# A change to a kernel

A Trainium2 kernel in raw Bass. Each change is traced through the code before it is run; then its result is given, and at the end why.

## The inputs

From the reference program:

~~~python
kernel_name = 'mk_flamingo_gated_d2_seqx_r8_9b3e4b'
~~~

The reference program's inputs, by name, type and shape:

~~~text
x: float32 [16, 128, 256]
ctx_2048: float32 [16, 128, 256]
mask_BxS2_if1: int32 [16, 128]
g_xattn: float32 [2]
g_ffn: float32 [2]
L0_xattn_ln_w: float32 [256]
L0_xattn_ln_b: float32 [256]
L0_xattn_wq: float32 [2048, 256]
L0_xattn_wq_scale: float32 []
L0_xattn_q_in_scale: float32 [256]
L0_xattn_wqx: float32 [2048, 256]
L0_xattn_wqx_scale: float32 []
L0_xattn_qx_in_scale: float32 [256]
L0_xattn_wk: float32 [1024, 256]
L0_xattn_wk_scale: float32 []
L0_xattn_k_in_scale: float32 [256]
L0_xattn_wv: float32 [1024, 256]
L0_xattn_wv_scale: float32 []
L0_xattn_v_in_scale: float32 [256]
L0_xattn_w_kv_x: float32 [2048, 256]
L0_xattn_qln_w: float32 [128]
L0_xattn_qln_b: float32 [128]
L0_xattn_kln_w: float32 [128]
L0_xattn_kln_b: float32 [128]
L0_xattn_qxln_w: float32 [128]
L0_xattn_qxln_b: float32 [128]
L0_xattn_kxln_w: float32 [128]
L0_xattn_kxln_b: float32 [128]
L0_xattn_wproj: float32 [256, 4096]
L0_xattn_proj_w_scale: float32 []
L0_xattn_proj_in_scale: float32 []
L0_xattn_proj_smooth: float32 [4096]
L0_ffn_gate_w: float32 [704, 256]
L0_ffn_up_w: float32 [704, 256]
L0_ffn_down_w: float32 [256, 704]
L0_ffn_gate_s: float32 [704]
L0_ffn_up_s: float32 [704]
L0_ffn_down_s: float32 [256]
L1_xattn_w_q: float32 [256, 256]
L1_xattn_w_k: float32 [64, 256]
L1_xattn_w_v: float32 [64, 256]
L1_xattn_w_o: float32 [256, 256]
L1_xattn_b_o: float32 [256]
L1_ffn_w_gate: float32 [256, 8]
L1_ffn_w1: float32 [8, 256, 1024]
L1_ffn_w2: float32 [8, 1024, 256]
~~~

## The kernel

This version passes the check below. Parts that the changes do not touch are left out, as marked.

~~~python
from contextlib import ExitStack
import numpy as np
import concourse.bass as bass
from concourse import mybir
F32 = mybir.dt.float32
FR = mybir.dt.float32r
BF16 = mybir.dt.bfloat16
I32 = mybir.dt.int32
U32 = mybir.dt.uint32
U16 = mybir.dt.uint16
ALU = mybir.AluOpType
ACT = mybir.ActivationFunctionType
AX = mybir.AxisListType.X
NB = 16
S = 128
H = 256
NT = NB * S
EPS = 1e-5
G = 8
N = G * NB
# ... lines 21 to 25 left out
NI = 6
E = 8
CAP = 256
# ... lines 29 to 32 left out
SC1 = float(1 / np.sqrt(8.0))
# ... lines 34 to 37 left out
    at, n = {}, 0
    for name in SMALL:
        at[name] = n
# ... lines 41 to 44 left out
        self.sem, self.n = sem, 0
    def up(self):
        self.n += 1
        return self.sem, 1
    def at(self):
        return self.sem, self.n
def build(nc, x, xctxT, maskT, maskrow, small, wqT, wqxT, wkT, wvT, wkvT, smooth, wprojT, gateT, upT, downT, downs,
          w1q, w1k, w1v, w1o, bo, wgate, w1, w2, out):
    AT, NSMALL = small_columns()
    ctx = ExitStack()
    with ctx:
        def sem(name):
            return ctx.enter_context(nc.semaphore("s_" + name))
# ... lines 58 to 60 left out
            def sb(name, shape, dt=F32):
                return stack.enter_context(nc.sbuf_tensor(name, shape, dt))
# ... lines 63 to 65 left out
        PA = psum("PA", [128, 1024])
        B1 = psum("B1", [128, 512])
        B2 = psum("B2", [128, 512])
        SS = psum("SS", [128, 512])
        PO = psum("PO", [128, 2, 512])
        PC = psum("PC", [128, 512])
        PT = PC[:, 256:512].bitcast(BF16)
        POa, POb = PO[:, 0, :], PO[:, 1, :]
        PAh = [PA[:, 0:512], PA[:, 512:1024]]
        sb = sbt(ctx)
        X = sb("X", [128, NB, H])
        sm = sb("sm", [128, NSMALL])
        identf = sb("identf", [128, 128])
        identb = sb("identb", [128, 128], BF16)
        negib = sb("negib", [128, 128], BF16)
# ... lines 81 to 83 left out
        XF = ZX[:, 0]
# ... lines 85 to 87 left out
        th = sb("th", [128, 4])
# ... lines 89 to 97 left out
        acs, vs, ps = Steps(s_act), Steps(s_dve), Steps(s_pool)
# ... lines 99 to 163 left out
        sb = sbt(att0)
# ... lines 165 to 174 left out
        sb = sbt(early)
# ... lines 176 to 178 left out
        sb = sbt(att0)
        PH1 = sb("PH1", [128, 4, H], FR)
# ... lines 181 to 209 left out
        half = sb("half", [128, 12])
# ... lines 211 to 223 left out
        s_S, s_mx, s_ST, s_ex, s_LO, s_y0, s_ys, s_rb, s_T2, s_rt, s_C, s_add = (
            sem(n) for n in ("S", "mx", "ST", "ex", "LO", "y0", "ys", "rb", "T2", "rt", "C", "add"))
# ... lines 226 to 775 left out
        def pool_weights_proj(p, g):
            p.wait_ge(s_ph, g + 1)
            p.tensor_tensor(PLo[g % 2][:].rearrange("p c n -> p (c n)"), WR[:], PH[g % 2][:].rearrange("p c n -> p (c n)"),
                            ALU.subtract).then_inc(s_pl, 1)
        def pool_rstd(p, i):
            j, h = divmod(i, 2)
            if h:
                v_ = vv[j % 2][:]
                p.wait_ge(s_red, 2 * j + 2)
                p.tensor_scalar(v_, v_, 1.0 / 128, EPS, ALU.mult, ALU.add).then_inc(*ps.up())
                p.wait_ge(*ps.at())
                p.tensor_tensor(yy[j % 2][:], v_, half[:], ALU.pow).then_inc(s_rstd, 1)
        def pool_rounded(p, i):
            p.wait_ge(s_ys, i + 1)
            p.tensor_tensor(RB[i % 2][:], YS[:], M[:], ALU.subtract).then_inc(s_rb, 1)
        def pool_attention_0(p):
            p.memset(identf[:], 0.0).then_inc(*ps.up())
# ... lines 793 to 795 left out
            p.memset(half[:], -0.5).then_inc(*ps.up())
# ... lines 797 to 838 left out
        sb = sbt(ctx)
# ... lines 840 to 846 left out
        zrow = nc.dram_tensor("zrow", [NT, H], F32, kind="Internal").ap()
        eout = nc.dram_tensor("eout", [2 * NT, H], F32, kind="Internal").ap()
# ... lines 849 to 855 stand in the diff
        qsc = nc.dram_tensor("qsc", [3, H, NT], BF16, kind="Internal").ap()
        ksc = nc.dram_tensor("ksc", [3, 64, NT], BF16, kind="Internal").ap()
        QPART = (0, 0, 1, 0, 2, 1)
        KPART = (0, 1, 0, 2, 0, 1)
        NP = len(QPART)
        ffn0 = ExitStack()
        sb = sbt(ffn0)
        DS = sb("DS", [128, H])
# ... lines 864 to 867 left out
        XL = sb("XL", [128, 2, NT], FR)
        GH = sb("GH", [128, 2, 2, INTER], FR)
        GL = sb("GL", [128, 2, 2, INTER], FR)
        DW = sb("DW", [128, NI, H])
        T16 = sb("T16", [128, 4096])
        WQ = sb("WQ", [128, 2, H])
        QS2 = [T16[:, 1536 * i:1536 * i + 1536].bitcast(BF16).rearrange("p (t z n) -> p t z n", t=2, z=3) for i in range(2)]
        RQ = [T16[:, 3072 + 512 * i:3584 + 512 * i] for i in range(2)]
        WK = sb("WK", [128, 2, 64])
# ... lines 877 to 883 stand in the diff
        mrow = HD[1][:].rearrange("p n t -> p (n t)")[:, 0:NT].bitcast(I32)
        mrf = mrow.bitcast(F32)
        bank = {0: (SS, POa), 1: (POb, PC)}
        s_f, s_gh, s_gl0, s_gl1, s_fd, s_dw = (sem(n) for n in ("f", "gh", "gl0", "gl1", "fd", "dw"))
        s_xh, s_xld, s_xlp = (sem(n) for n in ("xh", "xld", "xlp"))
# ... lines 889 to 896 stand in the diff
        def layer_root_count(layer, q4):
            return 3 * (layer - 1) + q4 + 1
        def layer_norm_count(layer, q4):
            return 4 * (layer - 1) + q4 + 1
        def after_attention_0(e):
            e.wait_ge(s_add, N)
            e.wait_ge(s_xf, 6)
        def sp_feed_forward_0(sp):
# ... lines 905 to 910 left out
            sp.dma_start(DS[:], downs.broadcast_to([128, H])).then_inc(s_fd, 16)
# ... lines 912 to 916 left out
            sp.dma_start(mrow, maskrow.broadcast_to([128, NT])).then_inc(s_row, 16)
            sp.dma_start(mcol[:], maskT).then_inc(s_row, 16)
            sp.dma_start(BO[:], bo.broadcast_to([128, H])).then_inc(s_row, 16)
            for q4 in range(4):
                if q4 < 2:
                    sp.wait_ge(s_kv, q4 + 1)
                    sp.dma_start(CT[q4], xc[:, :, 512 * q4 + 1024:512 * q4 + 1536]).then_inc(s_ct[q4 + 2], 16)
                sp.wait_ge(s_kl, q4 + 1)
                if q4:
# ... lines 926 to 932 stand in the diff
        def pe_gate_up(pe, q4, n):
            i = NI * q4 + n
            m = 128 if n < 5 else 64
            q = slice(512 * q4, 512 * q4 + 512)
# ... lines 937 to 949 left out
        def pe_down(pe, q4):
            for j in range(4):
                b = 4 * q4 + j
                ps_ = (B1, B2)[b % 2]
# ... lines 954 to 956 left out
                if j == 0:
                    pe.wait_ge(s_hd, NI * q4 + NI)
                if b >= 2:
                    pe.wait_ge(s_fx, b - 1)
                for n in range(NI):
                    m = 128 if n < 5 else 64
                    t = pe.matmul(ps_[:, 0:H], HD[q4 % 2][0:m, n, 128 * j:128 * j + 128], DW[0:m, n, :], start=n == 0,
                                  stop=n == NI - 1)
                t.then_inc(s_down, 1)
        def pe_keys_values(pe, q4):
            ct = CT[q4 % 2]
            if q4 == 0:
                pe.wait_ge(s_wkv, 32)
# ... lines 970 to 976 stand in the diff
            for j in range(4):
                for c in range(2):
                    t = pe.matmul(PAh[1][:, 64 * j:64 * j + 64], ct[:, c, 128 * j:128 * j + 128], WV[:, c, :], start=c == 0,
                                  stop=c == 1)
            t.then_inc(s_kv, 1)
        def pe_last_turn(pe):
            pe.wait_ge(s_lnorm, layer_norm_count(1, 3))
            for c, ps_ in ((0, B1), (1, B2)):
                for j in range(4):
                    t = pe.transpose(ps_[:, 128 * j:128 * j + 128], z_of(12 + j)[:, 128 * c:128 * c + 128], identf[:])
                t.then_inc(s_tz, 1)
        def pe_query_turn(pe, q4):
# ... lines 989 to 995 stand in the diff
                pe.wait_ge(s_qr, 2 * q4)
            for c, ps_ in enumerate((B1[:], B2[:]) if q4 == 3 else PAh):
                for j in range(4):
                    t = pe.transpose(ps_[:, 128 * j:128 * j + 128], z_of(4 * q4 + j)[:, 128 * c:128 * c + 128], identf[:])
# ... lines 1000 to 1031 left out
        def act_parts(a, q4):
            q = slice(512 * q4, 512 * q4 + 512)
            a.wait_ge(s_xf, 2 * q4 + 2)
            a.activation(XH[:, :, q], XF[:, :, q], ACT.Copy).then_inc(s_xh, 1)
        def act_silu(a, q4, n):
# ... lines 1037 to 1041 left out
            a.activation(SG[i % 2][0:m, :], bank[i % 2][0][0:m, :], ACT.Silu,
                         scale=sm[0:m, AT["gate_s"] + n:AT["gate_s"] + n + 1]).then_inc(s_silu, 1)
        def act_keys_values(a, q4):
            ks = KS[q4 % 2]
            a.wait_ge(s_kk, q4 + 1)
            if q4 >= 2:
                a.wait_ge(s_ks, 16 * (q4 - 1))
            a.activation(ks[:, 0, :], PAh[0][0:64, :], ACT.Copy).then_inc(s_ka, 1)
# ... lines 1050 to 1059 stand in the diff
                a.activation(XF[:, c, 1536:2048], ps_[:], ACT.Copy).then_inc(s_xf, 1)
            act_parts(a, 3)
        def act_query_turn(a, q4):
            for c, ps_ in enumerate((B1[:], B2[:]) if q4 == 3 else PAh):
# ... lines 1064 to 1067 left out
                a.activation(XF[:, c, 512 * q4:512 * q4 + 512], ps_, ACT.Copy).then_inc(s_qxt, 1)
        def act_query_proj(a, q4):
            qs = QS2[q4 % 2]
            if q4 == 0:
                a.wait_ge(s_kv, 4)
                a.wait_ge(s_ks, 64)
            if q4 >= 2:
                a.wait_ge(s_qst[q4 - 2], 32)
            for ti, ps_ in enumerate((SS[:], POa) if q4 == 3 else PAh):
                a.wait_ge(s_qp, 2 * q4 + ti + 1)
                a.activation(qs[:, ti, 0, :], ps_, ACT.Copy).then_inc(s_qpa, 1)
                a.wait_ge(s_qr, 2 * q4 + ti + 1)
                a.activation(qs[:, ti, 1, :], RQ[ti], ACT.Copy).then_inc(s_qpa, 1)
        def act_feed_forward_0(a):
            after_attention_0(a)
            a.wait_ge(s_f, 32)
            for n in range(2):
                a.activation(GH[:, n], GR[:, n], ACT.Copy).then_inc(s_gh, 1)
# ... lines 1086 to 1101 left out
        def dve_parts(v, q4):
            q = slice(512 * q4, 512 * q4 + 512)
            v.wait_ge(s_xh, q4 + 1)
            v.tensor_tensor(XL[:, :, q], XF[:, :, q], XH[:, :, q], ALU.subtract).then_inc(s_xld, 1)
# ... lines 1106 to 1112 left out
            v.scalar_tensor_tensor(out=HD[q4 % 2][0:m, n, :], in0=bank[i % 2][1][0:m, :],
                                   scalar=sm[0:m, AT["up_s"] + n:AT["up_s"] + n + 1], in1=SG[i % 2][0:m, :], op0=ALU.mult,
                                   op1=ALU.mult).then_inc(s_hd, 1)
# ... lines 1116 to 1129 stand in the diff
            v.wait_ge(*vs.at())
            v.tensor_scalar(mrf, mrf, 0.0, NEG, ALU.is_equal, ALU.mult).then_inc(*vs.up())
            v.wait_ge(*vs.at())
            v.wait_ge(s_caus, 1)
            v.tensor_tensor(MS[:], mrf.rearrange("p (b m) -> p b m", m=128),
                            caus[:].unsqueeze(1).broadcast_to([128, NB, 128]), ALU.add).then_inc(*vs.up())
            v.tensor_copy(mcf[:], mcol[:]).then_inc(*vs.up())
            v.wait_ge(*vs.at())
            v.tensor_scalar(mcf[:], mcf[:], 0.0, NEG, ALU.is_equal, ALU.mult)
            v.tensor_scalar(BO[:], BO[:], th[:, 1:2], None, ALU.mult).then_inc(s_mask, 1)
# ... lines 1140 to 1151 left out
        def dve_down(v, q4):
            for j in range(4):
                b = 4 * q4 + j
                v.wait_ge(s_down, b + 1)
                v.tensor_tensor(X[:, b, :], (B1, B2)[b % 2][:, 0:H], X[:, b, :], ALU.add).then_inc(s_fx, 1)
            v.wait_ge(s_fx, 4 * q4 + 4)
        def dve_query_proj(v, q4):
            qs = QS2[q4 % 2]
            for ti, ps_ in enumerate((SS[:], POa) if q4 == 3 else PAh):
                v.wait_ge(s_qpa, 4 * q4 + 2 * ti + 1)
                v.tensor_tensor(RQ[ti], ps_, qs[:, ti, 0, :], ALU.subtract).then_inc(s_qr, 1)
                v.wait_ge(s_qpa, 4 * q4 + 2 * ti + 2)
                v.tensor_tensor(qs[:, ti, 2, :], RQ[ti], qs[:, ti, 1, :], ALU.subtract).then_inc(s_ql, 1)
        def dve_feed_forward_0(v):
            after_attention_0(v)
            v.wait_ge(s_gh, 1)
            v.tensor_tensor(GL[:, 0], GR[:, 0], GH[:, 0], ALU.subtract).then_inc(s_gl0, 1)
# ... lines 1169 to 1171 left out
            v.tensor_scalar(DS[:], DS[:], th[:, 2:3], None, ALU.mult).then_inc(*vs.up())
# ... lines 1173 to 1202 left out
                            QS2[q4 % 2][:, ti]).then_inc(s_qst[q4], 16)
        def pool_parts(p, q4):
# ... lines 1205 to 1214 stand in the diff
        def pool_feed_forward_0(p):
            after_attention_0(p)
# ... lines 1217 to 1230 stand in the diff
            pool_query_stores(p, 0)
            pool_layer_root(p, 2, 2)
# ... lines 1233 to 1235 left out
        att1 = ExitStack()
        sb = sbt(att1)
# ... lines 1238 to 1266 stand in the diff
        def heads_at(i):
            b, d = divmod(i, 4)
            return b, 2 * d, slice(128 * b, 128 * b + 128)
        def after_feed_forward_0(e):
            e.wait_ge(s_ql, 8)
        def sp_next_rows(sp, k):
# ... lines 1273 to 1278 stand in the diff
            sp.dma_start(WG[:], wgate.rearrange("(c p) n -> p c n", p=128)).then_inc(s_wog, 16)
            sp.wait_ge(s_mask, 1)
            for q4 in range(4):
                sp.wait_ge(s_qst[q4], 32)
                for half in range(2):
                    for z in range(NP):
                        r0 = 64 * half + 8 * z
                        src = qsc[QPART[z]].rearrange("(a h d) t -> h d a t", h=2, d=8)[half]
# ... lines 1287 to 1292 stand in the diff
                                 trif.unsqueeze(1).broadcast_to([128, NT * H // 128 // 128, 128])).then_inc(s_z, 16)
                if n - 2 in NEXT:
                    sp_next_rows(sp, NEXT[n - 2])
        def pe_raw(pe, i):
# ... lines 1297 to 1303 stand in the diff
                pe.wait_ge(s_qg[b // 4], 16 * 2 * NP)
            for half in range(2):
                pe.matmul(PAh[half], identb[:], MS[:, b, :].unsqueeze(1).broadcast_to([128, 4, 128]), start=True, stop=False)
            for n in range(8):
                half, g2, pp = n // 4, n // 2 % 2, n % 2
                r = slice(64 * half, 64 * half + 8)
# ... lines 1310 to 1375 stand in the diff
                pe.wait_ge(s_mx, N + N1)
                pe.wait_ge(s_ex, N + N1)
            else:
                pe.wait_ge(s_lnorm, 8 + b // 4 + 1)
                pe.wait_ge(s_add, N + b + 5)
                if b:
                    pe.wait_ge(s_lg, b)
# ... lines 1383 to 1390 left out
                t = pe.matmul(next_bank(b)[:, 256:256 + E], XF[:, c, 128 * b:128 * b + 128], WG[:, c, :], start=c == 0, stop=c == 1)
            t.then_inc(s_lgp, 1)
# ... lines 1393 to 1445 stand in the diff
                         ACT.Copy).then_inc(s_xt, 1)
# ... lines 1447 to 1493 stand in the diff
                v.wait_ge(s_mask, 1)
            v.tensor_tensor(X[:, b, :], X[:, b, :], BO[:], ALU.add).then_inc(s_add, 1)
        def dve_logits(v, b):
            v.wait_ge(s_lgp, b + 1)
            v.tensor_copy(LG[:, b, :], next_bank(b)[:, 256:256 + E]).then_inc(s_lg, 1)
        def dve_next_root(v, k):
            v.wait_ge(s_add, N + next_bs[k][-1] + 1)
# ... lines 1501 to 1510 left out
        def dve_routing_constants(v):
# ... lines 1512 to 1514 left out
            for n_, dst in enumerate((order[:], bcol[:], pcol[:], spare[:].rearrange("p e z -> p (e z)"))):
                v.wait_ge(s_rcp, n_ + 2)
# ... lines 1517 to 1538 stand in the diff
                    dve_next_root(v, NEXT[n])
                if n - 2 in NEXT:
                    dve_next_scale(v, NEXT[n - 2])
                if n < N1:
# ... lines 1543 to 1559 stand in the diff
            p.memset(trif, 1.0).then_inc(*ps.up())
            p.wait_ge(*ps.at())
# ... lines 1562 to 1568 left out
        def pool_attention_1(p):
            after_feed_forward_0(p)
# ... lines 1571 to 1581 stand in the diff
        kv_stack.close()
        moe = ExitStack()
        sb = sbt(moe)
        slots = sb("slots", [128, CAP], BF16)
# ... lines 1586 to 1594 left out
        A = XF.rearrange("p c t -> p (c t)").bitcast(BF16)[:, 0:NB * CAP].rearrange("p (b s) -> p b s", s=CAP)
# ... lines 1596 to 1598 left out
        DH, DL = ([sb(f"DT{n}{i}", [128, 2, CAP], FR) for i in range(2)] for n in "HL")
        W1H, W1L = ([sb(f"W1{n}{i}", [128, 2, FF], FR) for i in range(2)] for n in "HL")
        W2H, W2L = ([sb(f"W2{n}{i}", [128, 8, H], FR) for i in range(2)] for n in "HL")
        HF = [sb(f"HF{i}", [128, 2, CAP]) for i in range(2)]
        HH, HL = (sb(f"HT{n}", [128, 8, CAP], FR) for n in "HL")
        EO = [sb(f"EO{i}", [128, 2, H]) for i in range(2)]
        GA = XF.rearrange("p c t -> p (c t)").rearrange("p (b h) -> p b h", h=H)
        MX, SUM, KEEP, LOC, WGT = (rm[:, i, :] for i in range(5))
# ... lines 1607 to 1619 stand in the diff
            return ap.unsqueeze(1).broadcast_to([128, NB, E])
        def after_attention_1(e):
            e.wait_ge(s_lg, NB)
            e.wait_ge(s_xt, NB)
        def sp_load_w(sp, x_):
            i = x_ % 2
            if x_ >= 2:
                sp.wait_ge(s_wl, F16 + 2 * (x_ - 1))
                sp.wait_ge(s_w3, F16 + 2 * (x_ - 1))
            sp.dma_start(W1[i][:], w1[x_].rearrange("(c p) n -> p c n", p=128)).then_inc(s_e[i], 16)
            sp.dma_start(W2[i][:], w2[x_].rearrange("(c p) n -> p c n", p=128)).then_inc(s_e[i], 16)
        def sp_experts(sp):
# ... lines 1632 to 1641 left out
            for q4 in range(4):
                sp.wait_ge(s_fx, F16 + E + q4 + 1)
                sp.dma_start(ov[:, 4 * q4:4 * q4 + 4, :], X[:, 4 * q4:4 * q4 + 4, :]).then_inc(s_out, 16)
            sp.wait_ge(s_out, 64)
        def pe_routing(pe):
            pe.wait_ge(s_oh, 1)
# ... lines 1648 to 1650 left out
            t.then_inc(s_who, 1)
            pe.wait_ge(s_oh, 2)
            for b in range(NB):
                pe.wait_ge(s_A, b + 1)
# ... lines 1655 to 1657 left out
            t.then_inc(s_who, 1)
        def pe_tokens_turn(pe, x_):
            i = x_ % 2
            pe.wait_ge(s_d[i], 32 * (x_ // 2 + 1))
            if x_:
                pe.wait_ge(s_lg, F16 + x_)
# ... lines 1664 to 1668 left out
        def pe_hidden_1(pe, x_, f2):
            i, n = x_ % 2, 4 * x_ + f2
            ps_ = (SS, B1)[n % 2]
            if f2 == 0:
                pe.wait_ge(s_wl, F16 + 2 * x_ + 2)
                pe.wait_ge(s_lg, F16 + x_ + 1)
            if n >= 2:
                pe.wait_ge(s_silu, F24 + n - 1)
# ... lines 1677 to 1683 left out
        def pe_output(pe, x_):
            i = x_ % 2
            if x_:
                pe.wait_ge(s_fx, F16 + x_)
            pe.wait_ge(s_w3, F16 + 2 * x_ + 2)
            for ff in range(8):
                if ff % 2 == 0:
                    pe.wait_ge(s_hd, F24 + 4 * x_ + ff // 2 + 1)
                for s2 in range(2):
                    ps_ = (B2, PC)[s2]
# ... lines 1694 to 1749 left out
        def dve_routing(v):
            v.tensor_reduce(MX, LG[:], AX, ALU.max).then_inc(*vs.up())
            v.wait_ge(*vs.at())
            v.tensor_tensor(LG[:], LG[:], bc(MX), ALU.subtract).then_inc(s_sub, 1)
            v.wait_ge(s_sub, 1)
# ... lines 1755 to 1758 left out
            v.tensor_reduce(MX, OH[:], AX, ALU.max).then_inc(*vs.up())
            v.wait_ge(*vs.at())
            v.tensor_tensor(OHB, OH[:], bc(MX), ALU.is_equal).then_inc(s_oh, 1)
            v.wait_ge(s_oh, 1)
            v.tensor_tensor(R[:, :, 0, :], OHB, bc(bcol[:]), ALU.mult)
            v.tensor_scalar(R[:, :, 1, :], OHB, pcol[:, 0:1], None, ALU.mult).then_inc(s_oh, 1)
            v.wait_ge(s_who, 1)
            v.tensor_tensor(OH[:], locs.rearrange("p (b e) -> p b e", e=E), OHB, ALU.mult).then_inc(*vs.up())
            v.wait_ge(*vs.at())
            v.tensor_reduce(LOC, OH[:], AX, ALU.add).then_inc(*vs.up())
            v.wait_ge(*vs.at())
            v.wait_ge(s_slots, 1)
            for b in range(NB):
                v.tensor_scalar(A[:, b, :], slots[:], rm[:, 3, b:b + 1], None, ALU.is_equal).then_inc(s_A, 1)
            v.wait_ge(s_who, 2)
            for z in range(2):
# ... lines 1775 to 1777 left out
                v.scalar_tensor_tensor(out=TI[:, :, z], in0=w[:, 0:E], scalar=128.0, in1=TU[:, :, z], op0=ALU.mult,
                                       op1=ALU.add).then_inc(*vs.up())
            v.wait_ge(*vs.at())
            v.tensor_copy(gidx[:], TI[:]).then_inc(s_idx, 1)
            for z in range(2):
                v.tensor_tensor(TU[:, :, z], who[z][:, 2 * E:3 * E], spare[:, :, z], ALU.mult).then_inc(*vs.up())
            v.tensor_tensor(TI[:], TI[:], spare[:], ALU.add).then_inc(*vs.up())
            v.wait_ge(*vs.at())
            v.tensor_tensor(TI[:], TI[:], TU[:], ALU.subtract).then_inc(*vs.up())
            v.wait_ge(*vs.at())
            v.tensor_copy(sidx[:], TI[:]).then_inc(s_idx, 1)
            v.wait_ge(s_exp, 1)
            v.tensor_reduce(SUM, L2[:], AX, ALU.add).then_inc(*vs.up())
            v.wait_ge(*vs.at())
            v.reciprocal(SUM, SUM).then_inc(*vs.up())
            v.wait_ge(*vs.at())
            v.tensor_scalar(SUM, SUM, th[:, 3:4], None, ALU.mult).then_inc(*vs.up())
            v.tensor_scalar(KEEP, LOC, float(CAP), None, ALU.is_lt).then_inc(*vs.up())
            v.wait_ge(*vs.at())
            v.tensor_tensor(WGT, SUM, KEEP, ALU.mult).then_inc(s_wgt, 1)
        def dve_split_w(v, x_):
            i = x_ % 2
            if x_ >= 2:
                v.wait_ge(s_gate, F24 + 4 * (x_ - 1))
            for z in range(2):
                h, l, r = (w[i][:].rearrange("p c n -> p (c n)")[:, 1024 * z:1024 * z + 1024] for w in (W1H, W1L, W1))
                v.wait_ge(s_wh, F16 + 4 * x_ + z + 1)
                v.tensor_tensor(l, r, h, ALU.subtract).then_inc(s_wl, 1)
        def dve_tokens(v, x_):
            i = x_ % 2
            v.wait_ge(s_xt, F16 + x_ + 1)
            if x_ >= 2:
                v.wait_ge(s_gate, F24 + 4 * (x_ - 1))
            v.tensor_tensor(DL[i][:].rearrange("p c s -> p (c s)"), POa, DH[i][:].rearrange("p c s -> p (c s)"),
                            ALU.subtract).then_inc(s_lg, 1)
# ... lines 1813 to 1819 stand in the diff
        def dve_output(v, x_):
            i = x_ % 2
            v.wait_ge(s_down, F16 + x_ + 1)
            if x_ >= 2:
                v.wait_ge(s_st[i], 32 * (x_ // 2))
            v.tensor_copy(EO[i][:, 0, :], B2[:, 0:H])
            v.tensor_copy(EO[i][:, 1, :], PC[:, 0:H]).then_inc(s_fx, 1)
        def dve_experts(v):
# ... lines 1828 to 1838 left out
            v.wait_ge(s_wgt, 1)
# ... lines 1840 to 1845 left out
        def pool_gather(p, x_):
            i = x_ % 2
            if x_ == 0:
                p.wait_ge(s_idx, 1)
                p.wait_ge(s_zr, 16 * NB)
            if x_ >= 2:
                p.wait_ge(s_nt, F16 + x_ - 1)
# ... lines 1853 to 1855 left out
        def pool_split_w(p, x_):
            i = x_ % 2
            if x_ >= 2:
                p.wait_ge(s_down, F16 + x_ - 1)
            for z in range(2):
                h, l, r = (w[i][:].rearrange("p c n -> p (c n)")[:, 1024 * z:1024 * z + 1024] for w in (W2H, W2L, W2))
                p.wait_ge(s_wh, F16 + 4 * x_ + z + 3)
                p.tensor_tensor(l, r, h, ALU.subtract).then_inc(s_w3, 1)
        def pool_scatter(p, x_):
            i = x_ % 2
            p.wait_ge(s_fx, F16 + x_ + 1)
            if x_ == 0:
                p.wait_ge(s_idx, 2)
# ... lines 1869 to 1872 left out
        def pool_experts(p):
# ... lines 1874 to 1876 left out
            p.tensor_copy(slots[:], si[:]).then_inc(s_slots, 1)
# ... lines 1878 to 1921 left out
def lay_out(a):
# ... lines 1923 to 1931 left out
    p0, p1 = "L0_xattn_", "L1_xattn_"
# ... lines 1933 to 1965 left out
~~~

## The check

Each version is built for the chip and then run in the instruction-level simulator with its race detector on. The run must end, and the outputs must be finite and agree with the reference within bounds. A version can fail by a data race, a semaphore race, a deadlock, NaN or inf, wrong values, a read of memory that it has not written, or a refusal by the build. The simulator fills memory that was never written with NaN and refuses most reads of bytes that still belong to an earlier tile.

## Change 1, to the kernel above

~~~diff
--- before.py
+++ after.py
@@ -849,7 +849,8 @@
         kv_stack = ExitStack()
         sb = sbt(kv_stack)
         K6 = sb("K6", [128, G, NT], BF16)
-        VS = sb("VS", [128, NB, G, 18])
+        VS = sb("VS", [128, NB, G, 9])
+        ones1 = sb("ones1", [128, 128], BF16)
         MS = sb("MS", [128, NB, 128], BF16)
         mcf = sb("mcf", [128, NB])
         BO = sb("BO", [128, H])
@@ -877,7 +878,6 @@
         WV = sb("WV", [128, 2, 64])
         CT = [T16[:, 1024 * i:1024 * i + 1024].rearrange("p (c n) -> p c n", c=2) for i in range(2)]
         KS = [T16[0:64, 2048 + 768 * i:2816 + 768 * i].bitcast(BF16).rearrange("p (z n) -> p z n", z=3) for i in range(2)]
-        VR = [sb(f"VR{i}", [128, 256], FR) for i in range(2)]
         RK = HD[1][:].rearrange("p n t -> p (n t)")[0:64, NT:NT + 512]
         caus = sb("caus", [128, 128])
         mcol = sb("mcol", [128, NB], I32)
@@ -889,8 +889,8 @@
         s_gate, s_up, s_silu, s_hd, s_down, s_fx = (sem(n) for n in ("gate", "up", "silu", "hd", "down", "fx"))
         s_wkv, s_wq, s_row = (sem(n) for n in ("wkv", "wq", "row"))
         s_ct = [sem(f"ct{i}") for i in range(4)]
-        s_kk, s_kv, s_ka, s_kr, s_kl, s_kvr, s_klo, s_kvs, s_ks, s_kg = (
-            sem(n) for n in ("kk", "kv", "ka", "kr", "kl", "kvr", "klo", "kvs", "ks", "kg"))
+        s_kk, s_kv, s_ka, s_kr, s_kl, s_kvr, s_ks, s_kg = (
+            sem(n) for n in ("kk", "kv", "ka", "kr", "kl", "kvr", "ks", "kg"))
         s_vone, s_caus, s_mask = (sem(n) for n in ("vone", "caus", "mask"))
         s_qtt, s_qxt, s_qp, s_qpa, s_qr, s_ql = (sem(n) for n in ("qtt", "qxt", "qp", "qpa", "qr", "ql"))
         s_qst = [sem(f"qst{i}") for i in range(4)]
@@ -926,7 +926,10 @@
                     sp.wait_ge(s_ks, 16 * q4)
                 sp.dma_start(ksc[:, :, 512 * q4:512 * q4 + 512].rearrange("a f t -> f a t"), KS[q4 % 2]).then_inc(s_ks, 16)
             sp.wait_ge(s_ks, 64)
+            sp.wait_ge(s_vone, 2)
             for half in range(2):
+                sp.dma_start(K6[64 * half + 48:64 * half + 49, :, :].rearrange("o g (b t) -> o (g b) t", t=128),
+                             ones1[:]).then_inc(s_kg, 16)
                 for z in range(NP):
                     r0 = 64 * half + 8 * z
                     sp.dma_start(K6[r0:r0 + 8, :, :], ksc[KPART[z]].rearrange("(g d) t -> d g t", d=8)).then_inc(s_kg, 16)
@@ -970,7 +973,7 @@
             pe.wait_ge(s_ct[q4], 16)
             if q4:
                 pe.wait_ge(s_kr, q4)
-                pe.wait_ge(s_klo, q4)
+                pe.wait_ge(s_kvr, q4)
             for c in range(2):
                 t = pe.matmul(PAh[0][0:64, :], WK[:, c, :], ct[:, c, :], start=c == 0, stop=c == 1)
             t.then_inc(s_kk, 1)
@@ -989,7 +992,7 @@
             pe.wait_ge(s_lnorm, layer_norm_count(2, q4))
             if q4 == 0:
                 pe.wait_ge(s_kr, 4)
-                pe.wait_ge(s_klo, 4)
+                pe.wait_ge(s_kvr, 4)
             elif q4 == 3:
                 pe.wait_ge(s_fx, 16)
             else:
@@ -1050,10 +1053,8 @@
             a.wait_ge(s_kr, q4 + 1)
             a.activation(ks[:, 1, :], RK, ACT.Copy).then_inc(s_ka, 1)
             a.wait_ge(s_kv, q4 + 1)
-            if q4 >= 2:
-                a.wait_ge(s_kvs, q4 - 1)
-                a.wait_ge(s_klo, q4 - 1)
-            a.activation(VR[q4 % 2][:], PAh[1][:, 0:256], ACT.Copy).then_inc(s_kvr, 1)
+            a.activation(VS[:, 4 * q4:4 * q4 + 4, :, 0:8], PAh[1][:, 0:256].rearrange("p (b g d) -> p b g d", g=G, d=8),
+                         ACT.Copy).then_inc(s_kvr, 1)
         def act_last_turn(a):
             for c, ps_ in ((0, B1), (1, B2)):
                 a.wait_ge(s_tz, 6 + c + 1)
@@ -1116,14 +1117,11 @@
         def dve_keys_values(v, q4):
             ks = KS[q4 % 2]
             v.wait_ge(s_ka, 2 * q4 + 1)
+            if q4:
+                v.wait_ge(s_kl, q4)
             v.tensor_tensor(RK, PAh[0][0:64, :], ks[:, 0, :], ALU.subtract).then_inc(s_kr, 1)
             v.wait_ge(s_ka, 2 * q4 + 2)
             v.tensor_tensor(ks[:, 2, :], RK, ks[:, 1, :], ALU.subtract).then_inc(s_kl, 1)
-            v.wait_ge(s_kvr, q4 + 1)
-            if q4 == 0:
-                v.wait_ge(s_vone, 2)
-            v.tensor_tensor(VS[:, 4 * q4:4 * q4 + 4, :, 9:17], PAh[1][:, 0:256].rearrange("p (b g d) -> p b g d", g=G, d=8),
-                            VR[q4 % 2][:].rearrange("p (b g d) -> p b g d", g=G, d=8), ALU.subtract).then_inc(s_klo, 1)
         def dve_masks(v):
             v.wait_ge(s_row, 48)
             v.tensor_copy(mrf, mrow).then_inc(*vs.up())
@@ -1205,10 +1203,6 @@
             q = slice(512 * q4, 512 * q4 + 512)
             p.wait_ge(s_xh, q4 + 1)
             p.tensor_tensor(XL[:, :, q], XF[:, :, q], XH[:, :, q], ALU.subtract).then_inc(s_xlp, 1)
-        def pool_values_upper(p, q4):
-            p.wait_ge(s_kvr, q4 + 1)
-            p.tensor_copy(VS[:, 4 * q4:4 * q4 + 4, :, 0:8], VR[q4 % 2][:].rearrange("p (b g d) -> p b g d", g=G, d=8)).then_inc(
-                s_kvs, 1)
         def pool_layer_root(p, layer, q4):
             p.wait_ge(s_lguess, layer_root_count(layer, q4))
             root_rounds(p, ps, range(4 * q4, 4 * q4 + 4), s_lroot)
@@ -1217,14 +1211,12 @@
             p.wait_ge(s_gh, 2)
             p.tensor_tensor(GL[:, 1], GR[:, 1], GH[:, 1], ALU.subtract).then_inc(s_gl1, 1)
             pool_parts(p, 1)
-            for z in range(2):
-                p.memset(VS[:, :, :, 8 + 9 * z:9 + 9 * z], 1.0 - z).then_inc(s_vone, 1)
+            p.memset(VS[:, :, :, 8:9], 1.0).then_inc(s_vone, 1)
+            p.memset(ones1[:], 1.0).then_inc(s_vone, 1)
             p.memset(caus[:], 0.0).then_inc(*ps.up())
             p.wait_ge(*ps.at())
             p.affine_select(out=caus[:], in_=caus[:], compare_op=ALU.is_ge, fill=NEG, base=0, pattern=[[-1, 128]],
                             channel_multiplier=1).then_inc(s_caus, 1)
-            for q4 in range(4):
-                pool_values_upper(p, q4)
             pool_parts(p, 3)
             pool_layer_root(p, 2, 0)
             pool_layer_root(p, 2, 1)
@@ -1238,29 +1230,26 @@
         Q6 = sb("Q6", [128, 16, NT], BF16)
         WO = sb("WO", [128, 2, H])
         WG = sb("WG", [128, 2, E])
-        VP = [sb(f"VP{i}", [128, 9, 128], FR) for i in range(2)]
-        OTS = [sb(f"OTS{i}", [128, 512]) for i in range(2)]
         AO = [sb(f"AO{i}", [128, H]) for i in range(2)]
         AOT = sb("AOT", [128, 2, 128])
-        OS = sb("OS", [128, 4, 4, 9])
-        rl = sb("rl", [128, 4, 4])
-        P1 = [sb(f"P1{i}", [128, 1024]) for i in range(2)]
-        PH1 = [sb(f"PE1{i}", [128, 2, 512], FR) for i in range(2)]
-        PL1 = [sb(f"PL1{i}", [128, 2, 512], FR) for i in range(2)]
-        mx1 = [sb(f"mxb{i}", [128, 8], BF16) for i in range(2)]
+        rl = sb("rl", [128, 32])
+        P1 = [sb(f"P1{i}", [128, 1024]) for i in range(3)]
+        mxb = [sb(f"mxb{i}", [128, 32], BF16) for i in range(2)]
+        MT = [sb(f"MT{i}", [32, 128], BF16) for i in range(2)]
         ti = sb("ti", [128, 128], I32)
         trif = ti[:].bitcast(F32)
         OT = [B1, B2]
-        TR = [SS, PC]
         STB = PO[:].rearrange("p a n -> p (a n)")
         N1 = NB * 4
         s_wog = sem("wog")
         s_qg = [sem(f"qg{i}") for i in range(4)]
-        s_vpz, s_vp, s_sel, s_hi, s_lo, s_ot1, s_oe = (sem(n) for n in ("vpz", "vp", "sel", "hi", "lo", "ot1", "oe"))
+        s_sel, s_ot1, s_oe = (sem(n) for n in ("sel", "ot1", "oe"))
+        s_mt, s_mte = sem("mt"), sem("mte")
+        s_mr = [sem("mr0"), sem("mr1")]
         s_nt, s_xt, s_lgp, s_lg, s_zr = (sem(n) for n in ("nt", "xt", "lgp", "lg", "zr"))
         s_rcp, s_rcd, s_z = sem("rcp"), sem("rcd"), sem("z")
         next_bs = [range(0, 4), range(4, 8), range(8, 12), range(12, 15), range(15, 16)]
-        NEXT = {23: 0, 39: 1, 55: 2, 67: 3, 71: 4}
+        NEXT = {27: 0, 43: 1, 59: 2, 71: 3, 75: 4}
         def every(n, k, first, limit):
             i = (n - first) // k
             return i if n >= first and (n - first) % k == 0 and i < limit else None
@@ -1273,6 +1262,11 @@
             sp.wait_ge(s_lnorm, 8 + k + 1)
             for b in next_bs[k]:
                 sp.dma_start(zrow[128 * b:128 * b + 128, :], z_of(b)).then_inc(s_zr, 16)
+        def sp_maxima(sp, b):
+            sp.wait_ge(s_mte, b + 1)
+            for half in range(2):
+                sp.dma_start(Q6[64 * half + 48:64 * half + 49, :, 128 * b:128 * b + 128],
+                             MT[b % 2][16 * half:16 * half + 16, :]).then_inc(s_mr[b % 2], 16)
         def sp_attention_1(sp):
             sp.wait_ge(s_down, 16)
             sp.dma_start(WO[:], w1o.rearrange("(c p) n -> p c n", p=128)).then_inc(s_wog, 16)
@@ -1287,6 +1281,9 @@
                         sp.dma_start(Q6[r0:r0 + 8, :, 512 * q4:512 * q4 + 512], src[:, :, 512 * q4:512 * q4 + 512]).then_inc(
                             s_qg[q4], 16)
             for n in range(N1 + 14):
+                b = every(n, 4, 5, NB)
+                if b is not None:
+                    sp_maxima(sp, b)
                 if n == 40:
                     sp.wait_ge(s_rcp, 6)
                     sp.dma_start(eout[0:NT, :].rearrange("(p r) h -> p (r h)", p=128).rearrange("p (n f) -> p n f", f=128),
@@ -1297,7 +1294,7 @@
             b, g0, tok_ = heads_at(i)
             if i == 0:
                 pe.wait_ge(s_mask, 1)
-                pe.wait_ge(s_kg, 16 * 2 * NP)
+                pe.wait_ge(s_kg, 16 * 2 * (NP + 1))
             else:
                 pe.wait_ge(s_mx, N + i)
             if i % 16 == 0:
@@ -1310,66 +1307,58 @@
                 t = pe.matmul(PA[:, 128 * n:128 * n + 128], Q6[r, 2 * (g0 + g2) + pp, tok_], K6[r, g0 + g2, tok_],
                               start=False, stop=n % 4 == 3)
             t.then_inc(s_S, 1)
+        def pe_max_turn(pe, b):
+            pe.wait_ge(s_mx, N + 4 * b + 4)
+            if b:
+                pe.wait_ge(s_mte, b)
+            if b >= 3:
+                pe.wait_ge(s_oe, b - 2)
+            pe.matmul(SS[0:32, 256:384], mxb[b % 2][:], negib[:], start=True, stop=True).then_inc(s_mt, 1)
         def pe_shifted_1(pe, i):
             b, g0, tok_ = heads_at(i)
-            pe.wait_ge(s_mx, N + i + 1)
+            if i % 4 == 0:
+                pe.wait_ge(s_mr[b % 2], 32 * (b // 2 + 1))
             if i:
                 pe.wait_ge(s_ex, N + i)
-            for n in range(8):
-                pe.matmul(STB[:, 128 * n:128 * n + 128], mx1[i % 2][:, n:n + 1].broadcast_to([128, 128]), negib[:],
-                          start=n % 4 == 0, stop=False)
             for half in range(2):
-                r = slice(64 * half, 64 * half + 8 * NP)
+                r = slice(64 * half, 64 * half + 8 * NP + 1)
                 for g2 in range(2):
                     g = g0 + g2
                     o = 512 * half + 256 * g2
-                    t = pe.matmul(STB[:, o:o + 256], K6[r, g, tok_], Q6[r, 2 * g:2 * g + 2, tok_], start=False, stop=g2 == 1)
+                    t = pe.matmul(STB[:, o:o + 256], K6[r, g, tok_], Q6[r, 2 * g:2 * g + 2, tok_], start=True, stop=True)
             t.then_inc(s_ST, 1)
         def pe_weigh_1(pe, i):
             b, g0, tok_ = heads_at(i)
-            u = i // 2
-            ps_ = OT[u % 2]
-            vp = VP[b % 2][:].rearrange("p g n -> p (g n)")
-            pe.wait_ge(s_lo, i + 1)
-            if i % 4 == 0:
-                pe.wait_ge(s_vp, b + 1)
-            if u >= 2 and i % 2 == 0:
-                pe.wait_ge(s_rt, N + u - 1)
-            for g2 in range(2):
+            pe.wait_ge(s_sel, i + 1)
+            if i % 4 == 0 and b >= 2:
+                pe.wait_ge(s_y0, N + b - 1)
+            for n in range(8):
+                half, g2, pp = n // 4, n // 2 % 2, n % 2
                 g = g0 + g2
-                o = 128 * (g + 1) - 32 * (g % 4)
-                n = slice(256 * g2, 256 * g2 + 256)
-                pe.matmul(ps_[:], vp[:, o:o + 128], PH1[i % 2][:, :, n], start=g % 4 == 0, stop=False)
-                t = pe.matmul(ps_[:], vp[:, o:o + 128], PL1[i % 2][:, :, n], start=False, stop=g % 4 == 3)
+                o = 9 * (4 * g + 2 * pp + half)
+                t = pe.matmul(OT[b % 2][:, o:o + 9], P1[i % 3][:, 128 * n:128 * n + 128], VS[:, b, g, :], start=True, stop=True)
             t.then_inc(s_LO, 1)
-        def pe_turn_1(pe, u):
-            b = u // 2
-            pe.wait_ge(s_rt, N + u + 1)
-            if u % 2 == 0 and b:
+        def pe_out_turn(pe, b):
+            pe.wait_ge(s_y0, N + b + 1)
+            pe.wait_ge(s_mte, min(b + 3, NB))
+            if b:
                 pe.wait_ge(s_oe, b)
-            if u % 2 and b:
-                pe.wait_ge(s_add, N + b)
-            if u % 2 and b >= 5:
-                pe.wait_ge(s_lg, b - 4)
-            for j in range(4):
-                pp, half = divmod(j, 2)
-                o = 256 * half + 128 * pp
-                t = pe.transpose(TR[u % 2][:, 128 * j:128 * j + 128], OTS[u % 2][:, o:o + 128], identf[:])
-            t.then_inc(s_T2, 1)
-        def pe_out_turn(pe, b):
-            pe.wait_ge(s_y0, N + 2 * b + 2)
             for c in range(2):
-                t = pe.transpose(TR[0][:, 128 * c:128 * c + 128], AO[b % 2][:, 128 * c:128 * c + 128], identf[:])
+                t = pe.transpose(SS[:, 128 * c:128 * c + 128], AO[b % 2][:, 128 * c:128 * c + 128], identf[:])
             t.then_inc(s_ot1, 1)
         def pe_out_proj(pe, b):
             pe.wait_ge(s_oe, b + 1)
             if b == 0:
                 pe.wait_ge(s_wog, 32)
+            else:
+                pe.wait_ge(s_add, N + b)
+            if b >= 5:
+                pe.wait_ge(s_lg, b - 4)
             for c in range(2):
-                t = pe.matmul(TR[1][:, 0:H], AOT[:, c, :], WO[:, c, :], start=c == 0, stop=c == 1)
+                t = pe.matmul(PC[:, 0:H], AOT[:, c, :], WO[:, c, :], start=c == 0, stop=c == 1)
             t.then_inc(s_C, 1)
         def next_bank(b):
-            return (PAh[0], PAh[1], POa, POb)[b - 12] if b >= 12 else TR[1]
+            return (PAh[0], PAh[1], POa, POb)[b - 12] if b >= 12 else PC
         def pe_next_turn(pe, b):
             if b >= 12:
                 pe.wait_ge(s_lnorm, 8 + 3 + (b == 15) + 1)
@@ -1393,53 +1382,50 @@
         def pe_attention_1(pe):
             after_feed_forward_0(pe)
             for n in range(N1 + 14):
-                b = every(n, 4, 29, NB - 4)
+                b = every(n, 4, 33, NB - 4)
                 if b is not None:
                     pe_logits(pe, b)
-                b = every(n, 4, 10, NB)
+                b = every(n, 4, 14, NB)
                 if b is not None:
                     pe_out_turn(pe, b)
-                u = every(n, 2, 7, 2 * NB)
-                if u is not None:
-                    pe_turn_1(pe, u)
-                if 0 <= n - 2 < N1:
-                    pe_shifted_1(pe, n - 2)
-                if 0 <= n - 4 < N1:
-                    pe_weigh_1(pe, n - 4)
-                b = every(n, 4, 11, NB)
+                b = every(n, 4, 5, NB)
+                if b is not None:
+                    pe_max_turn(pe, b)
+                if 0 <= n - 7 < N1:
+                    pe_shifted_1(pe, n - 7)
+                if 0 <= n - 9 < N1:
+                    pe_weigh_1(pe, n - 9)
+                b = every(n, 4, 15, NB)
                 if b is not None:
                     pe_out_proj(pe, b)
                 if n < N1:
                     pe_raw(pe, n)
-                b = every(n, 4, 28, NB - 4)
+                b = every(n, 4, 32, NB - 4)
                 if b is not None:
                     pe_next_turn(pe, b)
             for b in range(NB - 4, NB):
                 pe_next_turn(pe, b)
             for b in range(NB - 4, NB):
                 pe_logits(pe, b)
+        def act_max_turned(a, b):
+            a.wait_ge(s_mt, b + 1)
+            if b >= 2:
+                a.wait_ge(s_mr[b % 2], 32 * (b // 2))
+            a.activation(MT[b % 2][:], SS[0:32, 256:384], ACT.Copy).then_inc(s_mte, 1)
         def act_expo_1(a, i):
             b = i // 4
             if i == 0:
                 a.wait_ge(s_qst[2], 32)
                 a.wait_ge(s_qst[3], 32)
             a.wait_ge(s_ST, N + i + 1)
-            if i >= 2:
-                a.wait_ge(s_lo, i - 1)
-            a.activation(P1[i % 2][:], STB, ACT.Exp, bias=mcf[:, b:b + 1], scale=SC1).then_inc(s_ex, 1)
-        def act_upper(a, i):
-            a.wait_ge(s_sel, i + 1)
-            if i >= 2:
-                a.wait_ge(s_LO, N + i - 1)
-            a.activation(PH1[i % 2][:].rearrange("p a n -> p (a n)"), P1[i % 2][:], ACT.Copy).then_inc(s_hi, 1)
-        def act_evac_out(a, u):
-            a.wait_ge(s_LO, N + 2 * u + 2)
-            a.activation(OTS[u % 2][:], OT[u % 2][:], ACT.Copy).then_inc(s_rt, 1)
+            if i >= 3:
+                a.wait_ge(s_LO, N + i - 2)
+            a.activation(P1[i % 3][:], STB, ACT.Exp, bias=mcf[:, b:b + 1], scale=SC1).then_inc(s_ex, 1)
         def act_out_turn(a, b):
             a.wait_ge(s_ot1, b + 1)
             if b:
                 a.wait_ge(s_C, N + b)
-            a.activation(AOT[:].rearrange("p c n -> p (c n)"), TR[0][:, 0:256], ACT.Copy).then_inc(s_oe, 1)
+            a.activation(AOT[:].rearrange("p c n -> p (c n)"), SS[:, 0:256], ACT.Copy).then_inc(s_oe, 1)
         def act_next_turn(a, b):
             a.wait_ge(s_nt, b + 1)
             a.activation(XF[:, :, 128 * b:128 * b + 128], next_bank(b)[:, 0:256].rearrange("p (c n) -> p c n", c=2),
@@ -1447,47 +1433,38 @@
         def act_attention_1(a):
             after_feed_forward_0(a)
             for n in range(N1 + 14):
-                u = every(n, 2, 6, 2 * NB)
-                if u is not None:
-                    act_evac_out(a, u)
-                b = every(n, 4, 10, NB)
+                b = every(n, 4, 5, NB)
+                if b is not None:
+                    act_max_turned(a, b)
+                b = every(n, 4, 14, NB)
                 if b is not None:
                     act_out_turn(a, b)
-                if 0 <= n - 3 < N1:
-                    act_upper(a, n - 3)
-                if 0 <= n - 2 < N1:
-                    act_expo_1(a, n - 2)
-                b = every(n, 4, 28, NB - 4)
+                if 0 <= n - 7 < N1:
+                    act_expo_1(a, n - 7)
+                b = every(n, 4, 32, NB - 4)
                 if b is not None:
                     act_next_turn(a, b)
             for b in range(NB - 4, NB):
                 act_next_turn(a, b)
         def dve_maximum_1(v, i):
+            b, d = divmod(i, 4)
             v.wait_ge(s_S, N + i + 1)
-            if i >= 2:
-                v.wait_ge(s_ST, N + i - 1)
-            v.tensor_reduce(mx1[i % 2][:], PA[:].rearrange("p (j m) -> p j m", m=128), AX, ALU.max).then_inc(s_mx, 1)
-        def dve_lower(v, i):
-            v.wait_ge(s_hi, i + 1)
-            v.tensor_tensor(PL1[i % 2][:].rearrange("p a n -> p (a n)"), P1[i % 2][:],
-                            PH1[i % 2][:].rearrange("p a n -> p (a n)"), ALU.subtract).then_inc(s_lo, 1)
-        def dve_normalise(v, u):
-            b, hb = divmod(u, 2)
-            t4 = TR[u % 2][:].rearrange("p (j g c) -> p j g c", g=4, c=32)
-            v.wait_ge(s_T2, N + u + 1)
-            v.tensor_copy(OS[:], t4[:, :, :, 0:9]).then_inc(*vs.up())
-            v.wait_ge(*vs.at())
-            v.tensor_tensor(OS[:], t4[:, :, :, 9:18], OS[:], ALU.add).then_inc(*vs.up())
-            v.wait_ge(*vs.at())
-            v.reciprocal(rl[:], OS[:, :, :, 8]).then_inc(*vs.up())
-            v.wait_ge(*vs.at())
-            if hb == 0 and b >= 2:
+            if d == 0 and b >= 2:
+                v.wait_ge(s_mt, b - 1)
+            v.tensor_reduce(mxb[b % 2][:].rearrange("p (h a) -> p h a", h=2)[:, :, 4 * d:4 * d + 4],
+                            PA[:].rearrange("p (h a m) -> p h a m", h=2, m=128), AX, ALU.max).then_inc(s_mx, 1)
+        def dve_normalise(v, b):
+            o = OT[b % 2][:, 0:288].rearrange("p (h c) -> p h c", c=9)
+            v.wait_ge(s_LO, N + 4 * b + 4)
+            v.reciprocal(rl[:], o[:, :, 8]).then_inc(*vs.up())
+            v.wait_ge(*vs.at())
+            if b >= 2:
                 v.wait_ge(s_ot1, b - 1)
-            o = AO[b % 2][:, 128 * hb:128 * hb + 128].rearrange("p (g j d) -> p j g d", j=4, d=8)
-            v.tensor_tensor(o, OS[:, :, :, 0:8], rl[:].unsqueeze(3).broadcast_to([128, 4, 4, 8]), ALU.mult).then_inc(s_y0, 1)
+            v.tensor_tensor(AO[b % 2][:].rearrange("p (h d) -> p h d", d=8), o[:, :, 0:8],
+                            rl[:].unsqueeze(2).broadcast_to([128, 32, 8]), ALU.mult).then_inc(s_y0, 1)
         def dve_residual_1(v, b):
             v.wait_ge(s_C, N + b + 1)
-            v.scalar_tensor_tensor(out=X[:, b, :], in0=TR[1][:, 0:H], scalar=th[:, 1:2], in1=X[:, b, :], op0=ALU.mult,
+            v.scalar_tensor_tensor(out=X[:, b, :], in0=PC[:, 0:H], scalar=th[:, 1:2], in1=X[:, b, :], op0=ALU.mult,
                                    op1=ALU.add).then_inc(*vs.up())
             v.wait_ge(*vs.at())
             if b == 0:
@@ -1517,22 +1494,16 @@
                 v.tensor_copy(dst, ti[:, 0:dst.shape[1]]).then_inc(s_rcd, 1)
         def dve_attention_1(v):
             after_feed_forward_0(v)
-            for vp in VP:
-                t = v.tensor_scalar(vp[:].rearrange("p g n -> p (g n)"), identf[:, 0:1].broadcast_to([128, 1152]), 0.0, None,
-                                    ALU.mult)
-            t.then_inc(s_vpz, 1)
             for n in range(N1 + 14):
                 if n == 40:
                     dve_routing_constants(v)
-                b = every(n, 4, 29, NB - 4)
+                b = every(n, 4, 33, NB - 4)
                 if b is not None:
                     dve_logits(v, b)
-                u = every(n, 2, 7, 2 * NB)
-                if u is not None:
-                    dve_normalise(v, u)
-                if 0 <= n - 3 < N1:
-                    dve_lower(v, n - 3)
-                b = every(n, 4, 11, NB)
+                b = every(n, 4, 13, NB)
+                if b is not None:
+                    dve_normalise(v, b)
+                b = every(n, 4, 15, NB)
                 if b is not None:
                     dve_residual_1(v, b)
                 if n in NEXT:
@@ -1543,17 +1514,9 @@
                     dve_maximum_1(v, n)
             for b in range(NB - 4, NB):
                 dve_logits(v, b)
-        def pool_values(p, b):
-            if b == 0:
-                p.wait_ge(s_klo, 4)
-                p.wait_ge(s_kvs, 4)
-                p.wait_ge(s_vpz, 1)
-            if b >= 2:
-                p.wait_ge(s_LO, N + 4 * b - 4)
-            p.tensor_copy(VP[b % 2][:, 1:9, 0:18], VS[:, b]).then_inc(s_vp, 1)
         def pool_select(p, i):
             p.wait_ge(s_ex, N + i + 1)
-            p1 = P1[i % 2][:].rearrange("p (h n) -> p h n", n=128)
+            p1 = P1[i % 3][:].rearrange("p (h n) -> p h n", n=128)
             p.affine_select(out=p1, in_=p1, compare_op=ALU.is_ge, fill=0.0, base=0, pattern=[[0, 8], [1, 128]],
                             channel_multiplier=-1).then_inc(s_sel, 1)
         def pool_routing_constants(p):
@@ -1571,11 +1534,8 @@
             for n in range(N1 + 14):
                 if n == 40:
                     pool_routing_constants(p)
-                b = every(n, 4, 0, NB)
-                if b is not None:
-                    pool_values(p, b)
-                if 0 <= n - 2 < N1:
-                    pool_select(p, n - 2)
+                if 0 <= n - 7 < N1:
+                    pool_select(p, n - 7)
                 if n in NEXT and NEXT[n] <= 2:
                     pool_layer_root(p, 3, NEXT[n])
         att1.close()
@@ -1607,13 +1567,13 @@
         OHB = R[:, :, 2, :]
         locs = POa[:, 0:128]
         who = (B2[:, 0:3 * E], PC[:, 0:3 * E])
-        s_slots, s_sub, s_exp, s_oh, s_A, s_who, s_idx, s_wgt = (
-            sem(n) for n in ("slots", "sub", "exp", "oh", "A", "who", "idx", "wgt"))
+        s_slots, s_sub, s_exp, s_oh, s_A, s_who, s_idx, s_wgt, s_hi = (
+            sem(n) for n in ("slots", "sub", "exp", "oh", "A", "who", "idx", "wgt", "hi"))
         s_e = [sem("e0"), sem("e1")]
         s_d = [sem("d0"), sem("d1")]
         s_st = [sem("st0"), sem("st1")]
         s_out = sem("out")
-        F24, F16, A64 = 4 * NI, NB, N1
+        F24, F16 = 4 * NI, NB
         def bc(ap):
             return ap.unsqueeze(2).broadcast_to([128, NB, E])
         def be(ap):
@@ -1813,7 +1773,7 @@
         def dve_hidden_lower(v, x_, f2):
             n = 4 * x_ + f2
             hh, hl = (w[:, 2 * f2:2 * f2 + 2, :].rearrange("p f s -> p (f s)") for w in (HH, HL))
-            v.wait_ge(s_hi, A64 + n + 1)
+            v.wait_ge(s_hi, n + 1)
             if x_ and f2 == 0:
                 v.wait_ge(s_down, F16 + x_)
             v.tensor_tensor(hl, HF[n % 2][:].rearrange("p f s -> p (f s)"), hh, ALU.subtract).then_inc(s_hd, 1)
~~~

### Trace

1. Hunks in order.
- kv_stack: `VS` last dim 18 to 9; new `ones1`.
- ffn0: `VR` gone; `s_klo`, `s_kvs` gone.
- SP: waits `s_vone` 2, then fills K6 partitions 48 and 112 from `ones1`, on `s_kg`.
- PE key/value and query turn: `s_klo` becomes `s_kvr`. ACT writes `VS` directly. DVE gains a `s_kl` wait, loses its `VS` op. Pool loses `pool_values_upper`; its memsets change.
- att1: VP, OTS, OS, PH1, PL1 gone; `P1` x3, `mxb`, `MT`, `rl` 32; sems `s_mt`, `s_mte`, `s_mr`; `NEXT` moves by 4.
- Maxima: DVE to `mxb`, PE to SS[0:32,256:384], ACT to `MT`, SP to Q6 partitions 48 and 112.
- Shifted scores use 49 rows; weigh uses P1 as stationary operand; normalise, out turn, out proj and schedules change.
- moe: `s_hi` created there, `A64` dropped.

2. Values. ACT writes VS[...,0:8] from PAh[1] and ups `s_kvr`. PE writes PAh[1] for q4 after `pe.wait_ge(s_kvr, q4)`: trip 1 needs 1, trip 3 needs 3, and the query turn needs 4. ACT is now the only reader of that bank, so no DVE read is left unguarded. Column 8 comes from the Pool memset, on disjoint bytes. Does weigh see both? PE waited `s_kvr` 4 itself, and `s_kg` 224 follows SP's `s_vone` 2. Closed.

3. RK is overwritten by DVE at q4+1 while the earlier subtract may still read it; with `s_klo` gone that would be open, but `v.wait_ge(s_kl, q4)` names exactly that subtract. ACT's read of RK is covered by `s_ka` 2*q4+2, waited before that subtract.

4. K6 ones. Destination [1,128,128], source [128,128], 16384 elements each, partition in dim 0 only on each SBUF side, as the Trainium skill on DMA requires. `s_kg` total is 16*2*(6+1)=224, and `pe_raw` waits 224. Pool reaches its memsets after `pool_parts(p, 1)`, which does not depend on SP's later work, so no cycle. Whether the DMA builder objects to the extra unit dim is not shown in the printed lines; element counts agree.

5. Max layout. PA column block n=4*half+2*g2+pp; view (h a m) writes mxb column 16*half+4*d+a, a=2*g2+pp. MT row 16*half+j has j=4d+2*g2+pp=2*(g0+g2)+pp, which is the Q6 middle index. `negib` as moving operand gives out[32,128], the negated transpose; the values are bf16 already, so MT loses nothing. The ones row times this row adds -max per query. K=49 from partition 0 or 64 stays inside a 64-row strip, and each half writes its own PO bank. Values agree.

6. Are slots reused too early?
- mxb[b%2]: at d=0, b=2, DVE waits `s_mt` 1, the turn of block 0. At b=15 it waits 14, block 13. Right.
- MT[b%2]: ACT at b=2 waits `s_mr[0]` 32, both DMAs of block 0. SP issues block 2 only after `s_mte` 3, later than that. So at most one pair of DMAs counts on each semaphore, and `s_mr[b % 2]` >= 32*(b//2+1) cannot be met by mixed increments. The skill's shared-semaphore warning is satisfied.
- P1[i%3]: ACT at i=3 waits `s_LO` N+1, weigh 0; at 63 N+61, weigh 60. Right.

7. SS bank. Could PE write while ACT reads it? Max turn b is at n=5+4b, out turn b at 14+4b. Before max turn 3 (n=17) only out turn 0 (n=14) ran, and it waits `s_oe` 1. Before out turn 0, max turns 0,1,2 ran (5,9,13), and it waits `s_mte` 3. For b=13 to 15 the minimum clamps to 16. Previous max turns are covered by `s_mte` b. Every ACT read is closed before a PE write.

8. PC bank. Out proj b at 15+4b waits `s_add` N+b and, from b=5, `s_lg` b-4. Logits k at 33+4k: before out proj 5 (n=35), only logits 0. Next turn k at 32+4k follows out proj k+4 (31+4k) and waits `s_add` N+k+5. Both lags moved by 4 together, so the counts hold.

9. OT banks. Weigh for block b>=2 waits `s_y0` N+b-1, normalise b-2. Columns run to 9*31+9=288, inside 512. Each product has start=True, stop=True and nothing accumulates, so a cleared bit in the bank changes no neighbour; the skill says `first_mm` clears bits, not data. Shifted likewise holds one product per region. Stationary P1 and moving VS are both fp32. Normalise has one PSUM tensor input, `rl` being SBUF, as the skill demands. AO order h=4g+2pp+half equals the former (g j) with j=2pp+half.

10. Schedule and cycles. n=5: PE waits maxima 0 to 3, issued by n=3; ACT and SP follow; shifted 0 at n=7 waits `s_mr[0]` 32. SP at n=40 waits `s_rcp` 6; Pool reaches n=40 after select 32, which needs maxima of block 8, sent by SP at n=37. No cycle. `NEXT` 27: residual 3 is at 15+12=27 and precedes the root. 75: residual 15 at 75; its scale is at n=77, the last trip of 78. Weigh ends at n=72, normalise at 73, out turn at 74.

11. Space and aliases. kv_stack shrinks (VS 9216 to 4608 bytes, `ones1` 256). att1 shrinks too; Q6, WO and WG keep their relative offsets, so the early WO load behind `s_down` meets the same bytes. The later tiles move lower onto ffn0 tiles finished before `s_ql` 8; stores still reading QS2 are held off for P1 by the retained `s_qst` waits, and the other small tiles sit before P1's end.

12. `ti` also moves lower, so a moe tile may now cover it, while the `s_z` DMA reads it from n=40. Who waits `s_z` is in left-out lines, as are several moe tiles. This stays open without evidence of a fault. `s_hi` restarting at zero fits `v.wait_ge(s_hi, n + 1)`; other uses of dropped names would be in left-out lines.

13. Weighing: every printed count, layout and bank order closes. The riskiest new access is PE's read of the Q6 maxima row, closed by `pe.wait_ge(s_mr[b % 2], 32 * (b // 2 + 1))`. The residual risks are the moved `ti` and the DMA shapes with a unit dim. The forecast is a pass.

Verdict before the run: it passes the check (chance of passing: 73 in 100).

### Result

The version passed the check.

## Why change 1 passed

A near version failed with a data race:

~~~text
RaceCondition: Single-core race (core 0)
WRITE(HD1) without proper synchronization with prior op READ(HD1) which is DVE instruction #1760, but this WRITE is only synchronized with DVE instructions through #1759.
Prior Instruction I-19807 : DVE TensorTensor wait:S[s_ka]>=2 out=[dt.bfloat16@T16_set+5120:[[8192, 64], [1, 512]]] in=[dt.float32@HD1_set+2048:[[3072, 64], [1, 512]], dt.bfloat16@T16_set+4608:[[8192, 64], [1, 512]]] op=AluOpType.subtract  update:S[s_kl]++1
[cut]
~~~

From that version to this one:

~~~diff
--- before.py
+++ after.py
@@ -1118,4 +1118,6 @@
             ks = KS[q4 % 2]
             v.wait_ge(s_ka, 2 * q4 + 1)
+            if q4:
+                v.wait_ge(s_kl, q4)
             v.tensor_tensor(RK, PAh[0][0:64, :], ks[:, 0, :], ALU.subtract).then_inc(s_kr, 1)
             v.wait_ge(s_ka, 2 * q4 + 2)
~~~

The version most easily breaks at `RK`, a single buffer that DVE rewrites for each `q4`. Its first write is `v.tensor_tensor(RK, PAh[0][0:64, :], ks[:, 0, :], ALU.subtract)`; its last DVE read is the `ks[:, 2, :]` subtract, which ups `s_kl`. In the earlier kernel DVE ran a third operation after that read and before the next `q4`'s write, the `VS` subtract, after `v.wait_ge(s_kvr, q4 + 1)`; the next `PAh[0]` product also waited on that operation's `s_klo`. The change removes both; the product now waits on `s_kvr` instead, which ACT raises, as before, and which says nothing about the DVE read of `RK`.

The line that holds the order is `if q4:` `v.wait_ge(s_kl, q4)`. Without it the near version was refused: "WRITE(HD1) without proper synchronization with prior op READ(HD1)". `RK` is a view of `HD[1]`, and the printed prior instruction reads HD1, waits `s_ka` >= 2 and updates `s_kl`, so it is the `q4` 0 subtract. The writer is not named; it is likely the `q4` 1 write of `RK`.

With that writer, the message gives the rule: program order on DVE does not count as synchronization. The Trainium skill on the Vector engine likewise says its DRAIN is not a data-visibility fence, though its measurements are of read-after-write. Other reused buffers, `mxb`, `MT`, `P1` and the `OT` banks, have printed waits for their last readers.

On a chip. No chip run of this version is shown, and a pass in the simulator leaves that open.

The trace in hindsight. Step 3 decided it: it found the `RK` overwrite and named `v.wait_ge(s_kl, q4)` as its closing line, which the near run confirms. Recounted and right: `s_kg` 224, the `MT` lag of two blocks, `s_LO` N+61 at i=63, 288 columns of `OT`, residual 0 at 15 and 3 at 27. Step 7 is right that out turn 0 at n=14 follows max turns 0, 1 and 2 at 5, 9 and 13. One clause of step 11 is false: the other small tiles do not all sit before P1's end, since `mxb`, `MT` and `ti` are allocated after `P1`; only `AO`, `AOT` and `rl` come before it. The printed waits do not show that `mxb` and `MT` are held off until the last `QS2` stores end; the pass shows only that the checker found no race there. Step 11 also summed no addresses, and step 12 rested on left-out lines for `s_z` and the moe tiles. The pass settles for the checker the doubts on the unit dim in step 4 and on `ti` in step 12.

To carry over. When a change deletes an engine's operation together with its semaphore, list each single buffer that operation's waits also ordered, and check that a wait that covers the last reader, or an explicit drain, still precedes the next write, even on the same DVE queue.
